# A change to a kernel

A Trainium2 kernel in raw Bass. Each change is traced through the code before it is run; then its result is given, and at the end why.

## The inputs

From the reference program:

~~~python
kernel_name = 'mk_adj_preln_d4_adj_r2_6800c9'
~~~

The reference program's inputs, by name, type and shape:

~~~text
x: float32 [64, 128, 128]
adj: float32 [64, 128, 128]
nodemask: float32 [64, 128]
L0_gnn_weight: float32 [5, 128, 128]
L0_gnn_w_ih: float32 [384, 128]
L0_gnn_w_hh: float32 [384, 128]
L0_gnn_b_ih: float32 [384]
L0_gnn_b_hh: float32 [384]
L1_gnn_theta: float32 [128, 128]
L1_gnn_W_h: float32 [128, 128]
L1_gnn_W_t: float32 [128, 128]
L1_gnn_b_t: float32 [128]
L2_gnn_W1: float32 [5, 128, 256]
L2_gnn_b1: float32 [5, 256]
L2_gnn_W2: float32 [5, 256, 128]
L2_gnn_b2: float32 [5, 128]
L2_gnn_fusion_w: float32 [5]
L3_gnn_W: float32 [128, 128]
L3_gnn_b: float32 [128]
~~~

## The kernel

This version passes the check below. Parts that the changes do not touch are left out, as marked.

~~~python
import concourse.bass as bass
from concourse import mybir
from contextlib import ExitStack
LN_EPS = 1e-5
QUAD = 4
QUADS = 4
LAYERS = 5
GROUP_RUNS = [[(0, 25)], [(0, 9)], [(0, 1), (9, 15)], [(6, 9), (12, 15)], [(3, 6), (9, 12)]]
GROUP_GRAPHS = [4, 8, 16, 16, 16]
ZONE = 25
def graph_stack(nc, x, adj, nodemask, conv_w, w_ih, w_hh, b_ih, b_hh, theta, W_h, W_t, b_t,
                W1, b1, W2, b2, fusion_w, W3, b3, out):
    f32, f32r = mybir.dt.float32, mybir.dt.float32r
    ALU, ACT, AX = mybir.AluOpType, mybir.ActivationFunctionType, mybir.AxisListType
    B, N, D = x.shape
    RG = QUAD * QUADS
    HALF = RG // 2
    ROUNDS = B // RG
    STEPS = LAYERS * QUADS
    PRODUCED = STEPS + QUADS
# ... lines 21 to 24 left out
    TILES = [(g, t * G, G, G * SIZE[g]) for g, G in enumerate(GROUP_GRAPHS) for t in range(RG // G)]
    TILES.sort(key=lambda tile: tile[1] + tile[2])
    NT = len(TILES)
    ctx = ExitStack()
    with ctx:
# ... lines 30 to 32 left out
        ident = sb("ident", [128, 128])
        neg_half, neg_one, eps_ln, eps_deg = (sb(n, [128, RG]) for n in ("neg_half", "neg_one", "eps_ln", "eps_deg"))
        top_ones = sb("top_ones", [128, 128])
        gmask = [sb(f"gmask{g}", [128, GROUP_GRAPHS[g]]) for g in range(NG)]
        mask_nat = sb("mask_nat", [B, 128])
        w3T = sb("w3T", [128, 128])
# ... lines 39 to 44 left out
        bt_bc, b3_bc = sb("bt_bc", [128, 128]), sb("b3_bc", [128, 128])
# ... lines 46 to 51 left out
        x_res = sb("x_res", [128, RG, 128])
        edge = sb("edge", [128, RG, 128])
        adjT = sb("adjT", [128, RG, 128])
        adjTI = sb("adjTI", [128, RG, 128])
# ... lines 56 to 59 left out
        norm1, dis, dis_mask = sb("norm1", [128, RG]), sb("dis", [128, RG]), sb("dis_mask", [128, RG])
# ... lines 61 to 66 left out
        xn = sb("xn", [128, RG, 128])
        hT = sb("hT", [128, RG, 128])
# ... lines 69 to 74 left out
        gr, gz, rh, pre, gn, hd, zd = ([sb(f"{n}{i}", [128, 512]) for i in range(2)]
# ... lines 76 to 83 left out
        normT = sb("normT", [128, NT, 128])
        packed = sb("packed", [128, NT, 128])
        sup1 = sb("sup1", [128, 2, E])
        hid = sb("hid", [128, 2, EH, 128])
# ... lines 88 to 94 stand in the diff
        bank += [ctx.enter_context(nc.psum_tensor(f"bank{i}", [128, 512], f32)) for i in (6, 7)]
        T_BANK, G_BANK, R_BANK, Z_BANK, H_BANK, I_BANK, A_BANK, B_BANK = bank
        sem = {n: ctx.enter_context(nc.semaphore(n)) for n in (
            "weights_loaded", "late_weights_loaded", "x_loaded", "adj_loaded", "rows_loaded", "stored",
# ... lines 99 to 114 left out
        for L in range(4):
            for n in ("stats", "mv", "var", "pow", "rstd", "xn", "turned", "h"):
                sem[f"ln{L}_{n}"] = ctx.enter_context(nc.semaphore(f"ln{L}_{n}"))
        def cols(q):
            return slice(q * QUAD, (q + 1) * QUAD)
        def per_graph(t, q):
            return t[:, cols(q)].unsqueeze(2).to_broadcast([128, QUAD, 128])
        def per_quad(t):
            return t[:].unsqueeze(1).to_broadcast([128, QUAD, 128])
        def quad(t):
            return t.rearrange("p (b d) -> p b d", b=QUAD)
        def turns(stages, units=QUADS):
            def turn_of(turn):
                for n in reversed(range(len(stages))):
                    if 0 <= turn - n < units and stages[n]:
                        stages[n](turn - n)
            return [lambda turn=turn: turn_of(turn) for turn in range(units + len(stages) - 1)]
        def pipelined(stages, units=QUADS):
            for turn in turns(stages, units):
                turn()
        def middle_layers(second_layer, turn_zone, grouped):
            begun = {ENDS: (), ENDS + 1: (0,), ENDS + 2: (1,), ENDS + 3: range(2, len(grouped))}
            for t in range(3, ENDS + QUADS):
                second_layer[t]()
                if t >= ENDS:
                    if turn_zone:
# ... lines 141 to 159 stand in the diff
                     for ra in range(len(GROUP_RUNS[g])) for ca in range(len(GROUP_RUNS[g]))]
        block = ctx.enter_context(nc.Block())
        @block.sync
        def _(sp):
# ... lines 164 to 176 left out
            def load_x(r):
                for b in range(0, RG, HALF):
                    sp.dma_start(x_in[:, b:b + HALF], x[bass.ds(r * RG + b, HALF)].rearrange("b n d -> n b d")
                                 ).then_inc(sem["x_loaded"], 16)
# ... lines 181 to 187 left out
            sp.dma_start(bih[:], b_ih.rearrange("(g c) -> c g", g=3)).then_inc(w, 16)
            sp.dma_start(bhh[:], b_hh.rearrange("(g c) -> c g", g=3)).then_inc(w, 16)
            sp.dma_start(fw[:], fusion_w.partition_broadcast(128)).then_inc(w, 16)
# ... lines 191 to 193 left out
            for i, t in enumerate((theta, W_h, W_t)):
                sp.dma_start(wl1[:, i * 128:(i + 1) * 128], t).then_inc(w, 16)
            sp.dma_start(bt_bc[:], b_t.partition_broadcast(128)).then_inc(w, 16)
            sp.dma_start(b3_bc[:], b3.partition_broadcast(128)).then_inc(w, 16)
            sp.dma_start(w1_sb[:], W1.rearrange("g d e -> d g e")).then_inc(w, 16)
            for g in range(NG):
# ... lines 200 to 227 stand in the diff
                for j in range(QUAD):
                    last = nc.tensor.transpose(dst[:, j * 128:(j + 1) * 128], adj_in[:, q * QUAD + j, :], ident[:])
# ... lines 230 to 233 left out
            def turn_first_norm(r, q):
                pe.wait_ge(sem["ln0_xn"], r * QUADS + q + 1)
# ... lines 236 to 242 stand in the diff
                pe.wait_ge(sem["adjT_ready"], r * QUADS + QUADS)
                pe.wait_ge(sem["blocks_ready"], r + 1)
                for k, (g, b0, G, n) in enumerate(TILES):
                    half, at = BLOCK_AT[k]
                    last = nc.tensor.transpose((A_BANK, B_BANK)[half][0:n, at:at + n], blocks[0:n, k, 0:n], ident[0:n, 0:n])
                last.then_inc(sem["blocks_turned"], 1)
            def turn_h(new, s):
                pe.wait_ge(sem["h_new"], new)
# ... lines 251 to 253 left out
            def aggregate(step, s):
                pe.wait_ge(sem["hn_ready"], step + 1)
                for j in range(QUAD):
                    last = nc.tensor.matmul(G_BANK[:, j * 128:(j + 1) * 128], hn[s % 2][:, j, :],
                                            edge[:, s * QUAD + j, :], start=True, stop=True)
                last.then_inc(sem["g_made"], 1)
            def split_matmul(dst, w_hi, w_lo, m_hi, m_lo, start, stop):
# ... lines 261 to 267 stand in the diff
                pe.wait_ge(sem["h_lo_new"], steps + n + 1)
                pe.wait_ge(sem["hb_ready"], steps + n + 1)
                split_matmul(H_BANK, whh_hi[:, 2, :], whh_lo[:, 2, :], h_hi[s][:], h_lo[s][:], True, True).then_inc(sem["gates_h"], 1)
                pe.wait_ge(sem["r_ready"], steps + n + 1)
# ... lines 272 to 277 stand in the diff
                ch, cl = wc_hi[:, layer, :], wc_lo[:, layer, :]
                split_matmul(R_BANK, ch[:, 0:128], cl[:, 0:128], g_hi[k][:], g_lo[k][:], False, True).then_inc(sem["gates_r"], 1)
                pe.wait_ge(sem["pre_ready"], steps + n + 1)
                split_matmul(I_BANK, ch[:, 256:384], cl[:, 256:384], g_hi[k][:], g_lo[k][:], True, True).then_inc(sem["gates_n"], 1)
# ... lines 282 to 286 left out
            pe.wait_ge(sem["h_new"], QUADS)
# ... lines 288 to 295 left out
            nc.tensor.transpose(bank[5][:, 256:256 + B], mask_nat[:], ident[0:B, 0:B]).then_inc(sem["w_turned"], 1)
            pe.wait_ge(sem["w_turned_read"], 1)
            for l in range(LAYERS):
                fold = nc.tensor.matmul(bank[(0, 1, 6, 7, 2)[l]][:, 0:384], convT[:, l, :],
# ... lines 300 to 306 stand in the diff
                    if q:
                        pe.wait_ge(sem[f"ln{L}_h"], quads + q)
                    for j in range(QUAD):
                        last = nc.tensor.transpose(dst[:, j * 128:(j + 1) * 128], xn[:, q * QUAD + j, :], ident[:])
                    last.then_inc(sem[f"ln{L}_turned"], 1)
                def turn_out(q):
                    pe.wait_ge(sem["h_new"], r * PRODUCED + STEPS + q + 1)
# ... lines 314 to 347 left out
                def l1_aggregate(q):
# ... lines 349 to 353 left out
                    for j in range(QUAD):
                        last = nc.tensor.matmul(G_BANK[:, j * 128:(j + 1) * 128], adjT[:, q * QUAD + j, :],
                                                f_hom[:, q % 2, j * 128:(j + 1) * 128], start=True, stop=True)
                    last.then_inc(sem["l1_agg"], 1)
                second_layer = turns([turn_out, None, lambda q: turn_norm(1, q, T_BANK), l1_linear, l1_aggregate,
# ... lines 359 to 375 stand in the diff
                    for j in range(QUAD):
                        b = q * QUAD + j
                        last = nc.tensor.transpose(T_BANK[:, b * ZONE:(b + 1) * ZONE], xn[0:ZONE, b, :],
                                                   ident[0:ZONE, 0:ZONE])
                    last.then_inc(sem["zone_turned"], 1)
                tiles = snap(pe, r * NT)
                def l2_support(k):
                    g, b0, G, n = TILES[k]
                    pe.wait_ge(sem["packed_ready"], tiles + k + 1)
                    nc.tensor.matmul(R_BANK[0:n, 0:E], packed[:, k, 0:n], w1_sb[:, g, :],
                                     start=True, stop=True).then_inc(sem["l2_sup1"], 1)
                def l2_hidden(k):
# ... lines 388 to 393 left out
                def l2_support2(k):
                    g, b0, G, n = TILES[k]
                    pe.wait_ge(sem["l2_hid_read"], tiles + k + 1)
# ... lines 397 to 400 left out
                def l2_conv2(k):
                    g, b0, G, n = TILES[k]
                    pe.wait_ge(sem["l2_sup2_read"], tiles + k + 1)
                    if k:
# ... lines 405 to 447 stand in the diff
                i = 0 if L == 0 else 1
                if graphs[0] == 0:
                    act.wait_ge(sem[f"ln{L}_rstd"], r * QUADS + q + 1)
                for j in graphs:
                    b = q * QUAD + j
                    last = nc.scalar.activation(dst[0:parts, j, :], src[0:parts, b, :], ACT.Relu,
                                                bias=shift[i][0:parts, b:b + 1], scale=rstd[i][0:parts, b:b + 1])
                if graphs[-1] == QUAD - 1:
# ... lines 456 to 462 stand in the diff
                                     ).then_inc(sem["adjT_ready"], 1)
            def read_blocks(r, tiles):
                if tiles[0] == 0:
# ... lines 466 to 478 left out
            def step_of(steps, n, following=True, early=(), late=()):
# ... lines 480 to 494 left out
                act.wait_ge(sem["pre_ready"], steps + n + 2)
# ... lines 496 to 498 left out
            for q in range(QUADS):
                first_h(0, q)
            act.wait_ge(sem["wc_made"], 1)
            for l in range(LAYERS):
# ... lines 503 to 509 stand in the diff
                    nc.scalar.activation(hT[:, cols(q), :], quad(T_BANK[:, :]), ACT.Copy).then_inc(sem[f"ln{L}_h"], 1)
                def l1_read_linear(q):
# ... lines 512 to 515 left out
                    nc.scalar.activation(f_hom[:, k, :], R_BANK[:], ACT.Copy).then_inc(sem["l1_f_hom"], 1)
                    act.wait_ge(sem["l1_gate_lin"], quads + q + 1)
                    nc.scalar.activation(gate_th[k][:], Z_BANK[:], ACT.Tanh, scale=0.5).then_inc(sem["l1_gate"], 1)
                def l1_exp(q):
# ... lines 520 to 525 left out
                    nc.scalar.activation(ex[k][:], quad(neg[k][:, :]), ACT.Exp, scale=-1.0).then_inc(sem["l1_exp"], 1)
                second_layer = turns([None, lambda q: norm_relu(1, r, q, x_res, xn[:, cols(q), :]),
                                      lambda q: turned_norm(1, q), l1_read_linear, None, l1_exp, None,
                                      lambda q: norm_relu(2, r, q, x_res, xn[:, cols(q), :], ZONE)])
# ... lines 530 to 543 stand in the diff
                for k in range(STEPS):
                    step_of(r * STEPS, k, k + 1 < STEPS, early[k], late[k])
                    if k >= 17:
                        second_layer[k - 17]()
                def pack_zone(q):
# ... lines 549 to 560 left out
                tiles = snap(act, r * NT)
                def read_support(k):
                    n = TILES[k][3]
                    act.wait_ge(sem["l2_sup1"], tiles + k + 1)
                    nc.scalar.activation(sup1[0:n, k % 2, :], R_BANK[0:n, 0:E], ACT.Copy).then_inc(sem["l2_sup1_read"], 1)
                def read_hidden(k):
                    g, b0, G, n = TILES[k]
                    act.wait_ge(sem["l2_hid"], tiles + k + 1)
                    for e in range(EH):
                        last = nc.scalar.activation(hid[:, k % 2, e, 0:n], Z_BANK[:, e * 128:e * 128 + n], ACT.Relu,
# ... lines 571 to 590 stand in the diff
            nc.gpsimd.memset(neg_one[:], -1.0)
            nc.gpsimd.memset(eps_ln[:], LN_EPS)
# ... lines 593 to 595 left out
            nc.gpsimd.memset(ident[:], 0.0).then_inc(sem["cleared"], 1)
# ... lines 597 to 602 left out
            pool.sem_inc(sem["stored"], 16)
            for n in ("hb_ready", "r_ready", "z_ready", "pre_ready"):
                pool.sem_inc(sem[n], 1)
            def power(L, r, q):
                c, i = cols(q), 0 if L == 0 else 1
                pool.wait_ge(sem[f"ln{L}_mv"], r * QUADS + q + 1)
                nc.gpsimd.tensor_tensor(var_eps[i][:, c], mv[i][:, c, 1], eps_ln[:, c], ALU.add)
                nc.gpsimd.tensor_tensor(neg_mean[i][:, c], mv[i][:, c, 0], neg_one[:, c], ALU.mult).then_inc(sem[f"ln{L}_var"], 1)
                pool.wait_ge(sem[f"ln{L}_var"], r * QUADS + q + 1)
                nc.gpsimd.tensor_tensor(rstd[i][:, c], var_eps[i][:, c], neg_half[:, c], ALU.pow).then_inc(sem[f"ln{L}_pow"], 1)
                pool.wait_ge(sem[f"ln{L}_pow"], r * QUADS + q + 1)
                nc.gpsimd.tensor_tensor(shift[i][:, c], neg_mean[i][:, c], rstd[i][:, c], ALU.mult).then_inc(sem[f"ln{L}_rstd"], 1)
            def group_power(r):
                pool.wait_ge(sem["group_safe"], r + 1)
                nc.gpsimd.tensor_tensor(deg_pow[:], deg_safe[:], neg_half[:, 0:NT], ALU.pow).then_inc(sem["group_pow"], 1)
            def low_half(new, s):
                pool.wait_ge(sem["h_hi_new"], new + 1)
                nc.gpsimd.tensor_tensor(h_lo[s][:], h[s][:], h_hi[s][:].bitcast(f32), ALU.subtract).then_inc(sem["h_lo_new"], 1)
            for q in range(QUADS):
# ... lines 622 to 628 stand in the diff
                def add_identity(q):
                    pool.wait_ge(sem["adjT_ready"], quads + q + 1)
                    nc.gpsimd.tensor_tensor(adjTI[:, cols(q), :], adjT[:, cols(q), :],
                                            per_quad(ident), ALU.add).then_inc(sem["adjTI_made"], 1)
                def second_layer_degrees():
                    pool.wait_ge(sem["degs"], r * QUADS + QUADS)
                    nc.gpsimd.tensor_tensor(degs1[:], deg1[:], eps_deg[:], ALU.add)
                    nc.gpsimd.tensor_scalar(degs3[:], deg3[:], 1.0, 1e-8, ALU.add, ALU.add).then_inc(sem["degs_eps"], 1)
                    pool.wait_ge(sem["degs_eps"], r + 1)
                    nc.gpsimd.tensor_tensor(norm1[:], degs1[:], neg_half[:], ALU.pow).then_inc(sem["norm1_ready"], 1)
                def last_layer_degrees():
                    nc.gpsimd.tensor_tensor(dis[:], degs3[:], neg_half[:], ALU.pow).then_inc(sem["dis_ready"], 1)
                    pool.wait_ge(sem["dis_ready"], r + 1)
                    nc.gpsimd.tensor_tensor(dis_mask[:], dis[:], mask_r[:], ALU.mult).then_inc(sem["norms"], 1)
                def scale_adjT(q):
                    pool.wait_ge(sem["norm1_ready"], r + 1)
                    nc.gpsimd.tensor_tensor(adjT[:, cols(q), :], adjT[:, cols(q), :], per_graph(norm1, q),
                                            ALU.mult).then_inc(sem["adjT_scaled"], 1)
                def scale_adjTI(q):
                    pool.wait_ge(sem["adjTI_made"], quads + q + 1)
                    nc.gpsimd.tensor_tensor(adjTI[:, cols(q), :], adjTI[:, cols(q), :], per_graph(dis, q),
                                            ALU.mult).then_inc(sem["adjTI_scaled"], 1)
                def clear_fused():
                    nc.gpsimd.memset(fused[:], 0.0).then_inc(sem["fused_zero"], 1)
                second_layer = turns([lambda q: power(1, r, q), None, None, None, None, None,
# ... lines 654 to 669 stand in the diff
                    if k < STEPS - QUADS:
                        low_half(r * STEPS + (QUADS + k), k % QUADS)
                    for piece in beside[k]:
# ... lines 673 to 686 stand in the diff
                i = 0 if L == 0 else 1
# ... lines 688 to 690 left out
            def mean_variance(L, r, q, parts=128):
                i = 0 if L == 0 else 1
                dve.wait_ge(sem[f"ln{L}_stats"], r * QUADS + q + 1)
                pause(dve, "dve_passed")
                for j in range(QUAD):
                    last = nc.vector.bn_aggr(mv[i][0:parts, q * QUAD + j, :], stats[i][0:parts, q * QUAD + j, :])
                last.then_inc(sem[f"ln{L}_mv"], 1)
            def norm_stats(L, r, q, src, parts=128):
                graph_stats(L, q, src, parts)
                mean_variance(L, r, q, parts)
            def edges(r, q):
                if q == 0:
                    dve.wait_ge(sem["adj_loaded"], r * 32 + 32)
                nc.vector.tensor_scalar(edge[:, cols(q), :], adj_in[:, cols(q), :], 0.0, None,
                                        ALU.not_equal).then_inc(sem["edge_ready"], 1)
            def degrees_abs(q):
                nc.vector.tensor_reduce(out=deg1[:, cols(q)], in_=adj_in[:, cols(q), :], op=ALU.add, axis=AX.X,
                                        apply_absolute_value=True)
            def degrees(r, q):
                nc.vector.tensor_reduce(out=deg3[:, cols(q)], in_=adj_in[:, cols(q), :], op=ALU.add, axis=AX.X
                                        ).then_inc(sem["degs"], 1)
                if q == QUADS - 1:
                    dve.wait_ge(sem["degs"], r * QUADS + QUADS)
                    dve.sem_inc(sem["adj_in_free"], 1)
# ... lines 715 to 724 left out
            def group_norms(r):
                dve.wait_ge(sem["group_pow"], r + 1)
                nc.vector.tensor_tensor(dinv[:], deg_pow[:], deg_some[:], ALU.mult).then_inc(sem["group_sum"], 1)
                dve.wait_ge(sem["group_sum"], 3 * r + 3)
# ... lines 729 to 745 left out
            def split_h(new, s):
                dve.wait_ge(sem["h_new"], new + 1)
                nc.vector.tensor_copy(h_hi[s][:], h[s][:]).then_inc(sem["h_hi_new"], 1)
# ... lines 749 to 752 left out
            def step_of(steps, new, n, following=True, beside=()):
# ... lines 754 to 772 left out
                nc.vector.scalar_tensor_tensor(h[s][:], zd[k][:], 0.5, gn[k][:], ALU.mult, ALU.add).then_inc(sem["h_new"], 1)
# ... lines 774 to 809 left out
            dve.wait_ge(sem["dve_setup"], 2)
# ... lines 811 to 817 stand in the diff
                        dve.wait_ge(sem["x_loaded"], r * 32 + 64)
                    graph_stats(0, q, x_in)
                def l1_residual(q):
# ... lines 821 to 831 left out
                    norm_stats(1, r, q, x_res)
                def l1_gate(q):
                    k = q % 2
                    het = (H_BANK, I_BANK)[k]
                    if q == 0:
                        dve.wait_ge(sem["norm1_ready"], r + 1)
                        dve.wait_ge(sem["norms"], r + 1)
                    dve.wait_ge(sem["l1_gate"], quads + q + 1)
                    dve.wait_ge(sem["l1_agg"], quads + q + 1)
                    nc.vector.tensor_tensor(quad(agg_n[k][:, :]), quad(G_BANK[:, :]), per_graph(norm1, q), ALU.mult
                                            ).then_inc(sem["l1_agg_n"], 1)
# ... lines 843 to 853 left out
                def l1_finish(q):
                    k = q % 2
                    dve.wait_ge(sem["l1_exp"], quads + q + 1)
                    nc.vector.scalar_tensor_tensor(gated[k][:], mix[k][:], 0.0, ex[k][:, :, :].rearrange("p b d -> p (b d)"),
                                                   ALU.max, ALU.add).then_inc(sem["l1_elu"], 1)
                    dve.wait_ge(sem["l1_elu"], quads + q + 1)
                    nc.vector.scalar_tensor_tensor(x_res[:, cols(q), :], quad(gated[k][:, :]), -1.0, x_res[:, cols(q), :],
                                                   ALU.add, ALU.add).then_inc(sem["l1_out"], 1)
# ... lines 862 to 879 stand in the diff
                    for piece in after[k]:
                        piece()
                tiles = snap(dve, r * NT)
                def read_support2(k):
                    n = TILES[k][3]
                    dve.wait_ge(sem["l2_sup2"], tiles + k + 1)
                    nc.vector.tensor_copy(sup2[0:n, k % 2, :], H_BANK[0:n, 0:128]).then_inc(sem["l2_sup2_read"], 1)
                def add_group(k):
                    g, b0, G, n = TILES[k]
                    dve.wait_ge(sem["l2_conv2"], tiles + k + 1)
                    nc.vector.tensor_scalar(conv2[:, k % 2, 0:n], I_BANK[:, 0:n], b2_sb[:, g:g + 1], 0.0,
                                            ALU.add, ALU.max).then_inc(sem["l2_conv2_read"], 1)
                    dve.wait_ge(sem["l2_conv2_read"], tiles + k + 1)
                    if k:
                        dve.wait_ge(sem["l2_added"], tiles + k)
# ... lines 895 to 897 left out
                    for a, b in GROUP_RUNS[g]:
                        dst = fused[:, a:b, b0:b0 + G]
                        last = nc.vector.scalar_tensor_tensor(
                            dst, conv2[:, k % 2, m0 * G:(m0 + b - a) * G].rearrange("d (n b) -> d n b", b=G),
                            fshare[:, g:g + 1], dst, ALU.mult, ALU.add)
# ... lines 903 to 930 stand in the diff
def kernel(**inputs):
# ... lines 932 to 945 left out
~~~

## The check

Each version is built for the chip and then run in the instruction-level simulator with its race detector on. The run must end, and the outputs must be finite and agree with the reference within bounds. A version can fail by a data race, a semaphore race, a deadlock, NaN or inf, wrong values, a read of memory that it has not written, or a refusal by the build. The simulator fills memory that was never written with NaN and refuses most reads of bytes that still belong to an earlier tile.

## Change 1, to the kernel above

~~~diff
--- before.py
+++ after.py
@@ -88,7 +88,8 @@
         sup2 = sb("sup2", [128, 2, 128])
         conv2 = sb("conv2", [128, 2, 128])
         fused = sb("fused", [128, ZONE, RG])
-        y, scaled = zd, hd
+        y = [hT[:, q * QUAD:(q + 1) * QUAD, :] for q in range(QUADS)]
+        scaled = [packed[:, 4 * i:4 * i + QUAD, :] for i in range(2)]
         bank = [ctx.enter_context(nc.psum_tensor(f"bank{i}", [128, 512], f32)) for i in range(2)]
         quad_bank = ctx.enter_context(nc.psum_tensor("quad_bank", [128, 4, 512], f32))
         bank += [quad_bank[:, i, :] for i in range(4)]
@@ -141,19 +142,26 @@
                         turn_zone(t - ENDS)
                     for u in begun[t]:
                         grouped[u]()
+        def both(first, second):
+            def work():
+                first()
+                second()
+            return work
         def pause(engine, passed):
             engine.sem_inc(sem[passed], 1)
         def snap(engine, value):
             return value if isinstance(value, int) else engine.snap(value)
         def every_round(engine, work):
-            with engine.Fori(0, ROUNDS - 1) as r:
-                work(r, True)
-            work(ROUNDS - 1, False)
+            work(0, False, True)
+            with engine.Fori(1, ROUNDS - 1) as r:
+                work(r, True, True)
+            work(ROUNDS - 1, True, False)
         BLOCK_AT, used = [], [0, 0]
         for _, _, _, n in TILES:
             half = 0 if used[0] + n <= 512 else 1
             BLOCK_AT.append((half, used[half]))
             used[half] += n
+        LAST_LAYER_STEPS = 11
         ENDS = 7
         N_EARLY, N_LATE = 8, 13
         row_loads = [(g, t, ra, ca) for g in range(NG) for t in range(RG // GROUP_GRAPHS[g])
@@ -200,28 +208,35 @@
                 sp.dma_start(w2_sb[:, g], W2[g].rearrange("(k e) d -> e k d", k=EH)).then_inc(w, 16)
             sp.dma_start(b2_sb[:], b2.rearrange("g d -> d g")).then_inc(w, 16)
             sp.dma_start(b1_sb[:], b1.rearrange("g (k e) -> e g k", k=EH)).then_inc(w, 16)
-            def round_of_transfers(r, following):
+            def store_round(done):
+                for q in range(QUADS):
+                    sp.wait_ge(sem["out_ready"], done * QUADS + (q + 1 - QUADS))
+                    sp.dma_start(out[bass.ds(done * RG + (q * QUAD - RG), QUAD)].rearrange("b n d -> n b d"),
+                                 x_res[:, cols(q), :]).then_inc(sem["stored"], 16)
+            def round_of_transfers(r, before, following):
+                if following:
+                    sp.wait_ge(sem["ln0_xn"], r * QUADS + QUADS)
+                    load_x(r + 1)
+                if before:
+                    store_round(r)
                 sp.wait_ge(sem["stored"], r * (16 * QUADS) + 16)
                 for b in range(0, RG, HALF):
                     sp.dma_start(x_res[:, b:b + HALF], x[bass.ds(r * RG + b, HALF)].rearrange("b n d -> n b d")
                                  ).then_inc(sem["x_res_loaded"], 16)
                 if following:
-                    sp.wait_ge(sem["ln0_xn"], r * QUADS + QUADS)
-                    load_x(r + 1)
                     sp.wait_ge(sem["adj_in_free"], 2 * r + 2)
                     load_adjacency(r + 1)
                     sp.wait_ge(sem["rows_free"], r + 1)
                     load_rows(r + 1)
-                for q in range(QUADS):
-                    sp.wait_ge(sem["out_ready"], r * QUADS + q + 1)
-                    sp.dma_start(out[bass.ds(r * RG + q * QUAD, QUAD)].rearrange("b n d -> n b d"),
-                                 x_res[:, cols(q), :]).then_inc(sem["stored"], 16)
             every_round(sp, round_of_transfers)
+            store_round(ROUNDS)
             sp.wait_ge(sem["stored"], 16 + 16 * QUADS * ROUNDS)
         @block.tensor
         def _(pe):
-            def turn_adjacency(r, q):
+            def turn_adjacency(r, q, before):
                 dst = (A_BANK, B_BANK)[q % 2]
+                if before and q < 2:
+                    pe.wait_ge(sem["l3_y" if q == 0 else "l3_scaled"], r * QUADS)
                 pe.wait_ge(sem["adj_loaded"], r * 32 + 32)
                 if q >= 2:
                     pe.wait_ge(sem["adjT_ready"], r * QUADS + q - 1)
@@ -236,7 +251,7 @@
                 if q >= 2:
                     pe.wait_ge(sem["h_new"], r * PRODUCED + q - 1)
                 for j in range(QUAD):
-                    last = nc.tensor.transpose((H_BANK, I_BANK)[q % 2][:, j * 128:(j + 1) * 128],
+                    last = nc.tensor.transpose((A_BANK, B_BANK)[q % 2][:, j * 128:(j + 1) * 128],
                                                xn0[:, q * QUAD + j, :], ident[:])
                 last.then_inc(sem["ln0_turned"], 1)
             def turn_blocks(r):
@@ -261,7 +276,7 @@
                 nc.tensor.matmul(dst[:], w_hi, m_hi, start=start, stop=False)
                 nc.tensor.matmul(dst[:], w_lo, m_hi, start=False, stop=False)
                 return nc.tensor.matmul(dst[:], w_hi, m_lo, start=False, stop=stop)
-            def step_of(steps, new, n, following=True):
+            def step_of(steps, new, n, following=True, middle=None):
                 s, layer, k = n % QUADS, n // QUADS, n % 2
                 if following:
                     turn_h(new + n + 2, (n + 1) % QUADS)
@@ -272,6 +287,8 @@
                 split_matmul(R_BANK, whh_hi[:, 0, :], whh_lo[:, 0, :], h_hi[s][:], h_lo[s][:], True, False)
                 pe.wait_ge(sem["z_ready"], steps + n + 1)
                 split_matmul(Z_BANK, whh_hi[:, 1, :], whh_lo[:, 1, :], h_hi[s][:], h_lo[s][:], True, False)
+                if middle:
+                    middle()
                 pe.wait_ge(sem["g_lo_ready"], steps + n + 1)
                 if following:
                     aggregate(steps + n + 1, (n + 1) % QUADS)
@@ -300,7 +317,55 @@
                                         wihT[:, :, :].rearrange("e g c -> e (g c)"), start=True, stop=True)
             fold.then_inc(sem["wc_made"], 1)
             pe.wait_ge(sem["setup_done"], 1)
-            def round_of_products(r, following):
+            def last_layer(done):
+                middle, after = [None] * STEPS, [None] * STEPS
+                def number(q):
+                    return done * QUADS + (q + 1 - QUADS)
+                def back(q):
+                    if q == 0:
+                        pe.wait_ge(sem["l2_added"], done * NT)
+                    else:
+                        pe.wait_ge(sem["l2_out"], number(q - 1))
+                    for j in range(QUAD):
+                        last = nc.tensor.transpose(A_BANK[0:ZONE, j * 128:(j + 1) * 128], fused[:, :, q * QUAD + j], ident[:])
+                    last.then_inc(sem["l2_back"], 1)
+                def turn(q):
+                    pe.wait_ge(sem["ln3_xn"], number(q))
+                    if q:
+                        pe.wait_ge(sem["ln3_h"], number(q - 1))
+                    for j in range(QUAD):
+                        last = nc.tensor.transpose(B_BANK[:, j * 128:(j + 1) * 128], xn[:, q * QUAD + j, :], ident[:])
+                    last.then_inc(sem["ln3_turned"], 1)
+                def linear(q):
+                    pe.wait_ge(sem["ln3_h"], number(q))
+                    if q:
+                        pe.wait_ge(sem["l3_y"], number(q - 1))
+                    else:
+                        pe.wait_ge(sem["l2_out"], number(QUADS - 1))
+                    for j in range(QUAD):
+                        nc.tensor.matmul(A_BANK[:, j * 128:(j + 1) * 128], hT[:, q * QUAD + j, :], w3T[:],
+                                         start=True, stop=False)
+                        last = nc.tensor.matmul(A_BANK[:, j * 128:(j + 1) * 128], top_ones[:], b3_bc[:],
+                                                start=False, stop=True)
+                    last.then_inc(sem["l3_lin"], 1)
+                def aggregate_last(q):
+                    pe.wait_ge(sem["l3_y"], number(q))
+                    if q:
+                        pe.wait_ge(sem["l3_scaled"], number(q - 1))
+                    else:
+                        pe.wait_ge(sem["adjTI_scaled"], number(QUADS - 1))
+                        pe.wait_ge(sem["ln3_h"], number(QUADS - 1))
+                    for j in range(QUAD):
+                        last = nc.tensor.matmul(B_BANK[:, j * 128:(j + 1) * 128], adjTI[:, q * QUAD + j, :], y[q][:, j, :],
+                                                start=True, stop=True)
+                    last.then_inc(sem["l3_agg"], 1)
+                for q in range(QUADS):
+                    after[q] = lambda q=q: back(q)
+                    middle[3 + q] = lambda q=q: turn(q)
+                    after[4 + q] = lambda q=q: linear(q)
+                    middle[7 + q] = lambda q=q: aggregate_last(q)
+                return middle, after
+            def round_of_products(r, before, following):
                 quads = snap(pe, r * QUADS)
                 def turn_norm(L, q, dst):
                     pe.wait_ge(sem[f"ln{L}_xn"], quads + q + 1)
@@ -359,17 +424,19 @@
                                       None, None, None])
                 pe.wait_ge(sem["h_new"], r * PRODUCED + QUADS)
                 pe.wait_ge(sem["edge_ready"], quads + QUADS)
+                if before:
+                    pe.wait_ge(sem["l2_conv2_read"], r * NT)
                 turn_h(r * PRODUCED + 1, 0)
                 aggregate(r * STEPS, 0)
-                beside = [None] * STEPS
+                middle, after = last_layer(r) if before else ([None] * STEPS, [None] * STEPS)
                 for q in range(QUADS):
-                    beside[1 + q] = lambda q=q: turn_adjacency(r, q)
-                beside[15] = lambda: turn_blocks(r)
-                beside[17:] = second_layer[0:3]
+                    after[10 + q] = lambda q=q: turn_adjacency(r, q, before)
+                after[15] = lambda: turn_blocks(r)
+                after[17:] = second_layer[0:3]
                 for k in range(STEPS):
-                    step_of(r * STEPS, r * PRODUCED, k, following=k + 1 < STEPS)
-                    if beside[k]:
-                        beside[k]()
+                    step_of(r * STEPS, r * PRODUCED, k, k + 1 < STEPS, middle[k])
+                    if after[k]:
+                        after[k]()
                 def turn_zone(q):
                     pe.wait_ge(sem["ln2_xn"], quads + q + 1)
                     pause(pe, "pe_passed")
@@ -405,43 +472,17 @@
                         pe.wait_ge(sem["l2_conv2_read"], tiles + k)
                     nc.tensor.matmul(I_BANK[:, 0:n], sup2[0:n, k % 2, :], normT[0:n, k, 0:n],
                                      start=True, stop=True).then_inc(sem["l2_conv2"], 1)
-                middle_layers(second_layer, turn_zone, turns([l2_support, l2_hidden, l2_support2, l2_conv2], NT))
-                pe.wait_ge(sem["l2_added"], tiles + NT)
-                def l3_back(q):
-                    if q >= 2:
-                        pe.wait_ge(sem["l2_out"], quads + q - 1)
-                    for j in range(QUAD):
-                        last = nc.tensor.transpose((A_BANK, B_BANK)[q % 2][0:ZONE, j * 128:(j + 1) * 128],
-                                                   fused[:, :, q * QUAD + j], ident[:])
-                    last.then_inc(sem["l2_back"], 1)
-                def l3_linear(q):
-                    pe.wait_ge(sem["ln3_h"], quads + q + 1)
-                    if q:
-                        pe.wait_ge(sem["l3_y"], quads + q)
-                    for j in range(QUAD):
-                        nc.tensor.matmul(G_BANK[:, j * 128:(j + 1) * 128], hT[:, q * QUAD + j, :], w3T[:],
-                                         start=True, stop=False)
-                        last = nc.tensor.matmul(G_BANK[:, j * 128:(j + 1) * 128], top_ones[:], b3_bc[:],
-                                                start=False, stop=True)
-                    last.then_inc(sem["l3_lin"], 1)
-                def l3_aggregate(q):
-                    pe.wait_ge(sem["l3_y"], quads + q + 1)
-                    if q == 0:
-                        pe.wait_ge(sem["l2_out"], quads + QUADS)
-                        pe.wait_ge(sem["adjTI_scaled"], quads + QUADS)
-                    if q >= 2:
-                        pe.wait_ge(sem["out_ready"], quads + q - 1)
-                    for j in range(QUAD):
-                        last = nc.tensor.matmul((A_BANK, B_BANK)[q % 2][:, j * 128:(j + 1) * 128],
-                                                adjTI[:, q * QUAD + j, :], y[q % 2][:, j * 128:(j + 1) * 128],
-                                                start=True, stop=True)
-                    last.then_inc(sem["l3_agg"], 1)
-                def turn_norms(q):
-                    turn_norm(3, q, T_BANK)
-                    if following:
-                        turn_first_norm(r + 1, q)
-                pipelined([l3_back, None, turn_norms, l3_linear, l3_aggregate])
+                grouped = turns([l2_support, l2_hidden, l2_support2, l2_conv2], NT)
+                if following:
+                    for q in range(QUADS):
+                        grouped[4 + q] = both(grouped[4 + q], lambda q=q: turn_first_norm(r + 1, q))
+                middle_layers(second_layer, turn_zone, grouped)
             every_round(pe, round_of_products)
+            middle, after = last_layer(ROUNDS)
+            for k in range(LAST_LAYER_STEPS):
+                for piece in (middle[k], after[k]):
+                    if piece:
+                        piece()
         @block.scalar
         def _(act):
             def norm_relu(L, r, q, src, dst, parts=128, graphs=range(QUAD)):
@@ -456,7 +497,7 @@
                     last.then_inc(sem[f"ln{L}_xn"], 1)
             def first_h(r, q):
                 act.wait_ge(sem["ln0_turned"], r * QUADS + q + 1)
-                nc.scalar.activation(h[q][:], (H_BANK, I_BANK)[q % 2][:], ACT.Copy).then_inc(sem["h_new"], 1)
+                nc.scalar.activation(h[q][:], (A_BANK, B_BANK)[q % 2][:], ACT.Copy).then_inc(sem["h_new"], 1)
             def read_adjacency(r, q):
                 act.wait_ge(sem["adj_turned"], r * QUADS + q + 1)
                 nc.scalar.activation(adjT[:, cols(q), :], quad((A_BANK, B_BANK)[q % 2][:, :]), ACT.Copy
@@ -503,7 +544,24 @@
                 nc.scalar.activation(wc_hi[:, l, :], bank[(0, 1, 6, 7, 2)[l]][:, 0:384], ACT.Copy).then_inc(sem["wc_hi_made"], 1)
             act.wait_ge(sem["dve_setup"], 1)
             nc.scalar.activation(fexp[:], fw[:], ACT.Exp, bias=fmax[:]).then_inc(sem["fexp_done"], 1)
-            def round_of_activations(r, following):
+            def last_layer(done):
+                early, late = [()] * STEPS, [()] * STEPS
+                def normalise(q, graphs):
+                    norm_relu(3, done - 1, q, x_res, xn[:, cols(q), :], graphs=graphs)
+                def read_norm(q):
+                    act.wait_ge(sem["ln3_turned"], done * QUADS + (q + 1 - QUADS))
+                    nc.scalar.activation(hT[:, cols(q), :], quad(B_BANK[:, :]), ACT.Copy).then_inc(sem["ln3_h"], 1)
+                def read_linear(q):
+                    act.wait_ge(sem["l3_lin"], done * QUADS + (q + 1 - QUADS))
+                    nc.scalar.activation(y[q], quad(A_BANK[:, :]), ACT.Copy).then_inc(sem["l3_y"], 1)
+                for q in range(QUADS):
+                    early[2 + q] += (lambda q=q: normalise(q, range(0, 2)),)
+                    late[3 + q] = (lambda q=q: read_norm(q),)
+                    early[5 + q] += (lambda q=q: read_linear(q),)
+                for q in range(QUADS):
+                    late[2 + q] += (lambda q=q: normalise(q, range(2, 4)),)
+                return early, late
+            def round_of_activations(r, before, following):
                 quads = snap(act, r * QUADS)
                 def turned_norm(L, q):
                     act.wait_ge(sem[f"ln{L}_turned"], quads + q + 1)
@@ -530,14 +588,14 @@
                 turned_h(r * STEPS, 0)
                 aggregate_hi(r * STEPS, 0)
                 turned_h(r * STEPS + 1, 1)
-                early, late = [()] * STEPS, [()] * STEPS
+                early, late = last_layer(r) if before else ([()] * STEPS, [()] * STEPS)
                 for q in range(QUADS):
-                    early[2 + q] = (lambda q=q: read_adjacency(r, q),)
+                    early[11 + q] += (lambda q=q: read_adjacency(r, q),)
                 if following:
                     for b in range(RG):
                         def norm_graph(q=b // QUAD, j=b % QUAD):
                             norm_relu(0, r + 1, q, x_in, xn0[:, cols(q), :], graphs=[j])
-                        (late if b % 2 else early)[6 + b // 2] = (norm_graph,)
+                        (late if b % 2 else early)[7 + b // 2] += (norm_graph,)
                 for i in range(3):
                     part = range(NT * i // 3, NT * (i + 1) // 3)
                     (late if i % 2 else early)[16 + i // 2] = (lambda part=part: read_blocks(r, part),)
@@ -571,20 +629,16 @@
                                                     bias=b1_sb[:, g, e:e + 1])
                     last.then_inc(sem["l2_hid_read"], 1)
                 act.wait_ge(sem["late_weights_loaded"], 16 * N_LATE)
-                middle_layers(second_layer, pack_zone, turns([read_support, read_hidden, None, None], NT))
-                def normalise(q):
-                    norm_relu(3, r, q, x_res, xn[:, cols(q), :])
-                def read_norms(q):
-                    turned_norm(3, q)
-                    if following:
-                        first_h(r + 1, q)
-                def l3_read_linear(q):
-                    act.wait_ge(sem["l3_lin"], quads + q + 1)
-                    if q >= 2:
-                        act.wait_ge(sem["l3_agg"], quads + q - 1)
-                    nc.scalar.activation(y[q % 2][:], G_BANK[:], ACT.Copy).then_inc(sem["l3_y"], 1)
-                pipelined([None, normalise, read_norms, l3_read_linear])
+                grouped = turns([read_support, read_hidden, None, None], NT)
+                if following:
+                    for q in range(QUADS):
+                        grouped[5 + q] = both(grouped[5 + q], lambda q=q: first_h(r + 1, q))
+                middle_layers(second_layer, pack_zone, grouped)
             every_round(act, round_of_activations)
+            early, late = last_layer(ROUNDS)
+            for k in range(LAST_LAYER_STEPS):
+                for piece in early[k] + late[k]:
+                    piece()
         @block.gpsimd
         def _(pool):
             nc.gpsimd.memset(neg_half[:], -0.5)
@@ -622,7 +676,7 @@
                 power(0, 0, q)
             for q in range(QUADS):
                 low_half(q, q)
-            def round_of_small_work(r, following):
+            def round_of_small_work(r, before, following):
                 quads = snap(pool, r * QUADS)
                 def mask_of_round():
                     nc.gpsimd.tensor_copy(mask_r[:], mask_all[:, bass.ds(r * RG, RG)]).then_inc(sem["mask_round"], 1)
@@ -654,16 +708,16 @@
                                       lambda q: power(2, r, q)])
                 beside = [()] * STEPS
                 for q in range(QUADS):
+                    if before:
+                        beside[q] = (lambda q=q: power(3, r - 1, q),)
                     if following:
-                        beside[q] = (lambda q=q: power(0, r + 1, q),)
-                    beside[4 + q] = (lambda q=q: add_identity(q),)
-                beside[8] = (mask_of_round, lambda: group_power(r), second_layer_degrees)
-                beside[9] = (last_layer_degrees,)
-                beside[10] = (lambda: scale_adjT(0),)
-                beside[11] = tuple(lambda q=q: scale_adjT(q) for q in (1, 2, 3))
-                beside[12] = tuple(lambda q=q: scale_adjTI(q) for q in (0, 1))
-                beside[13] = tuple(lambda q=q: scale_adjTI(q) for q in (2, 3))
-                beside[14] = (clear_fused,)
+                        beside[4 + q] = (lambda q=q: power(0, r + 1, q),)
+                    beside[11 + q] = (lambda q=q: add_identity(q), lambda q=q: scale_adjT(q))
+                beside[8] = (mask_of_round, lambda: group_power(r))
+                beside[9] = (second_layer_degrees,)
+                if before:
+                    beside[10] = (lambda: pool.wait_ge(sem["out_ready"], r * QUADS),)
+                beside[15] = (clear_fused,)
                 for k in range(3):
                     beside[17 + k] = (second_layer[k],)
                 for k in range(STEPS):
@@ -673,14 +727,15 @@
                         piece()
                 for turn in second_layer[3:]:
                     turn()
+                last_layer_degrees()
                 if following:
-                    pipelined([lambda q: power(3, r, q), None, None,
-                               lambda q: low_half(r * STEPS + (STEPS + q), q)])
-                    pool.wait_ge(sem["out_ready"], quads + QUADS)
-                else:
                     for q in range(QUADS):
-                        power(3, r, q)
+                        low_half(r * STEPS + (STEPS + q), q)
+                for q in range(QUADS):
+                    scale_adjTI(q)
             every_round(pool, round_of_small_work)
+            for q in range(QUADS):
+                power(3, ROUNDS - 1, q)
         @block.vector
         def _(dve):
             def graph_stats(L, q, src, parts=128):
@@ -811,7 +866,28 @@
             nc.vector.reciprocal(finv[:], fsum[:]).then_inc(sem["dve_setup"], 1)
             dve.wait_ge(sem["dve_setup"], 3)
             nc.vector.tensor_scalar(fshare[:], fexp[:], finv[:], None, ALU.mult)
-            def round_of_elementwise(r, following):
+            def last_layer(done):
+                after = [()] * STEPS
+                def grouped_residual(q):
+                    dve.wait_ge(sem["l2_back"], done * QUADS + (q + 1 - QUADS))
+                    nc.vector.tensor_tensor(x_res[0:ZONE, cols(q), :], quad(A_BANK[:, :])[0:ZONE],
+                                            x_res[0:ZONE, cols(q), :], ALU.add).then_inc(sem["l2_out"], 1)
+                    dve.wait_ge(sem["l2_out"], done * QUADS + (q + 1 - QUADS))
+                    norm_stats(3, done - 1, q, x_res)
+                def finish(q):
+                    dve.wait_ge(sem["l3_agg"], done * QUADS + (q + 1 - QUADS))
+                    if q == 0:
+                        dve.wait_ge(sem["norms"], done)
+                    nc.vector.tensor_tensor(scaled[q % 2], quad(B_BANK[:, :]), per_graph(dis_mask, q),
+                                            ALU.mult).then_inc(sem["l3_scaled"], 1)
+                    dve.wait_ge(sem["l3_scaled"], done * QUADS + (q + 1 - QUADS))
+                    nc.vector.scalar_tensor_tensor(x_res[:, cols(q), :], scaled[q % 2], 0.0, x_res[:, cols(q), :],
+                                                   ALU.max, ALU.add).then_inc(sem["out_ready"], 1)
+                for q in range(QUADS):
+                    after[q] = (lambda q=q: grouped_residual(q),)
+                    after[7 + q] = (lambda q=q: finish(q),)
+                return after
+            def round_of_elementwise(r, before, following):
                 quads = snap(dve, r * QUADS)
                 def next_stats(q):
                     if q == 0:
@@ -862,18 +938,20 @@
                     dve.wait_ge(sem["l1_out"], quads + q + 1)
                     norm_stats(2, r, q, x_res, ZONE)
                 second_layer = turns([l1_residual, None, None, None, l1_gate, None, l1_finish, None])
-                gap, after = [()] * STEPS, [()] * STEPS
+                gap, after = [()] * STEPS, last_layer(r) if before else [()] * STEPS
                 for q in range(QUADS):
+                    if not before:
+                        gap[q], after[q] = (lambda q=q: degrees_abs(q),), (lambda q=q: degrees(r, q),)
                     if following:
-                        gap[q], after[q] = (lambda q=q: next_stats(q),), (lambda q=q: mean_variance(0, r + 1, q),)
-                    gap[4 + q], after[4 + q] = (lambda q=q: degrees_abs(q),), (lambda q=q: degrees(r, q),)
+                        gap[4 + q] = (lambda q=q: next_stats(q),)
+                        after[4 + q] += (lambda q=q: mean_variance(0, r + 1, q),)
                 gap[8] = (lambda: group_degrees(r),)
-                after[9] = (lambda: group_norms(r),)
+                after[9] += (lambda: group_norms(r),)
                 for half in range(2):
                     gap[10 + half] = (lambda half=half: group_blocks(r, half),)
                     gap[12 + half] = (lambda half=half: group_identity(r, half),)
                 for k in range(3):
-                    after[17 + k] = (second_layer[k],)
+                    after[17 + k] += (second_layer[k],)
                 aggregate_lo(r * STEPS, 0)
                 for k in range(STEPS):
                     step_of(r * STEPS, r * PRODUCED, k, k + 1 < STEPS, gap[k])
@@ -903,28 +981,18 @@
                         m0 += b - a
                     last.then_inc(sem["l2_added"], 1)
                 dve.wait_ge(sem["late_weights_loaded"], 16 * N_LATE)
-                middle_layers(second_layer, None, turns([None, None, read_support2, add_group], NT))
-                def l2_residual(q):
-                    dve.wait_ge(sem["l2_back"], quads + q + 1)
-                    nc.vector.tensor_tensor(x_res[0:ZONE, cols(q), :], quad((A_BANK, B_BANK)[q % 2][:, :])[0:ZONE],
-                                            x_res[0:ZONE, cols(q), :], ALU.add).then_inc(sem["l2_out"], 1)
-                    dve.wait_ge(sem["l2_out"], quads + q + 1)
-                    norm_stats(3, r, q, x_res)
-                    if following:
-                        edges(r + 1, q)
-                def l3_split(q):
-                    if following:
-                        split_h(r * PRODUCED + (PRODUCED + q), q)
-                def l3_finish(q):
-                    k = q % 2
-                    dve.wait_ge(sem["l3_agg"], quads + q + 1)
-                    nc.vector.tensor_tensor(quad(scaled[k][:, :]), quad((A_BANK, B_BANK)[k][:, :]), per_graph(dis_mask, q),
-                                            ALU.mult).then_inc(sem["l3_scaled"], 1)
-                    dve.wait_ge(sem["l3_scaled"], quads + q + 1)
-                    nc.vector.scalar_tensor_tensor(x_res[:, cols(q), :], quad(scaled[k][:, :]), 0.0, x_res[:, cols(q), :],
-                                                   ALU.max, ALU.add).then_inc(sem["out_ready"], 1)
-                pipelined([l2_residual, None, None, l3_split, l3_finish])
+                grouped = turns([None, None, read_support2, add_group], NT)
+                if following:
+                    for q in range(QUADS):
+                        grouped[2 + q] = both(grouped[2 + q], lambda q=q: edges(r + 1, q))
+                        grouped[2 + 2 * q] = both(grouped[2 + 2 * q], lambda q=q: degrees_abs(q))
+                        grouped[3 + 2 * q] = both(grouped[3 + 2 * q], lambda q=q: degrees(r + 1, q))
+                        grouped[6 + q] = both(grouped[6 + q], lambda q=q: split_h(r * PRODUCED + (PRODUCED + q), q))
+                middle_layers(second_layer, None, grouped)
             every_round(dve, round_of_elementwise)
+            for pieces in last_layer(ROUNDS):
+                for piece in pieces:
+                    piece()
 _INS = ['x', 'adj', 'nodemask', 'L0_gnn_weight', 'L0_gnn_w_ih', 'L0_gnn_w_hh', 'L0_gnn_b_ih', 'L0_gnn_b_hh',
         'L1_gnn_theta', 'L1_gnn_W_h', 'L1_gnn_W_t', 'L1_gnn_b_t', 'L2_gnn_W1', 'L2_gnn_b1', 'L2_gnn_W2',
         'L2_gnn_b2', 'L2_gnn_fusion_w', 'L3_gnn_W', 'L3_gnn_b']
~~~

### Trace

1. The diff, hunk by hunk.
 - Buffers: `y` becomes four quads of `hT`; `scaled` becomes `packed[:, 0:4]` and `packed[:, 4:8]`.
 - Helpers: `both` is added; `every_round` becomes round 0 (`before=False`), a loop from 1, then the last round (`following=False`).
 - SP: `load_x` moves first; the stores of round r-1 move into round r (`out_ready`, `stored`, `x_res`).
 - PE: `turn_adjacency` waits on `l3_y`/`l3_scaled` and moves to steps 10..13. The first norm goes to A/B instead of H/I. `last_layer` (A_BANK, B_BANK) runs in steps 0..10 of the next round.
 - ACT: `first_h` reads A/B; norm 3, `ln3_h` and `l3_y` move to the next round; adjacency reads move to steps 11..14.
 - Pool: `power(3)` moves to beside[0..3]; `second_layer_degrees` to 9; adjTI work later; `last_layer_degrees` goes after all of `second_layer`.
 - DVE: `last_layer` in steps 0..3 and 7..10; degrees in step 0..3 of round 0 or in the previous round's `grouped`; `edges` and `split_h` in `grouped`.

2. List lengths. NT = 4+2+1+1+1 = 9, so each `grouped` has 9+3 = 12 entries. The largest index used is 9 (DVE `3 + 2 * q` and `6 + q` at q=3), so all are in range.

3. SP counts. Round 1: `store_round(1)` waits `out_ready` ≥ 4+(q+1-4) = q+1, i.e. 1..4. `stored` starts at 16 and gains 64, and the x_res load of round 1 waits for 1·64+16 = 80, after all four stores. After the last round the final wait is 16+64·ROUNDS. The counts agree.

4. Does A_BANK collide between the deferred layer and its neighbours? In round r, PE first waits `h_new` ≥ r·PRODUCED+4, so all four `first_h` reads of A/B are complete. `back(q)` for q>0 waits `l2_out`; `linear(0)` waits for `l2_out` of quad 3; `turn_adjacency` at q=0 waits `l3_y` ≥ 4r. A_BANK is ordered.

5. B_BANK: `turn(q)` waits the previous `ln3_h`; `aggregate_last(0)` waits `ln3_h` of quad 3; later ones wait `l3_scaled`; adjacency q=1 waits `l3_scaled` ≥ 4r. Ordered as well.

6. New homes of `y` and `scaled`. `y[q]` is written after `l3_lin`, which follows the matmuls that read that quad of `hT`; shape [128,4,128] matches `quad(A_BANK[:, :])`. `packed` of round r-1 is read by `l2_support`, well before PE reaches `l3_agg`, which DVE waits for before writing `scaled`. These are SBUF and legal for both engines.

7. Does the moved Pool work still reach its consumers in time? The order in the new Pool round is: steps 0..19, then

 `for turn in second_layer[3:]:` / `turn()`

 and only then `last_layer_degrees()`. That function makes `dis_mask` and is the printed place with `.then_inc(sem["norms"], 1)`. In the old code it ran at beside[9].

 Who waits on `norms`? The new `finish` waits `norms` ≥ done at q=0, in the following round. But DVE `l1_gate` also has, at q=0:

 `dve.wait_ge(sem["norm1_ready"], r + 1)` / `dve.wait_ge(sem["norms"], r + 1)`

 Is that line altered by the diff? The DVE hunk at old 811 begins at new 866 (offset 55) and grows 7 lines to 28, offset 76. The next hunk is old 862, new 938, offset 76. Nothing changes between them, so the wait in `l1_gate` remains.

8. Can Pool get to `last_layer_degrees` before `l1_gate(0)` passes? Take round 0.
 - Pool's `second_layer` is `turns([lambda q: power(1, r, q), None, ..., lambda q: power(2, r, q)])`, and every turn is called before `last_layer_degrees`. The last stage includes `power(2, 0, 0)`, which waits `ln2_mv` ≥ 1.
 - `ln2_mv` is incremented by DVE in `mean_variance(2, ...)`, reached through `norm_stats(2, r, q, x_res, ZONE)`, after `dve.wait_ge(sem["l1_out"], quads + q + 1)`.
 - `l1_out` comes from DVE `l1_finish(0)`, two stages behind `l1_gate(0)` in DVE's own list `[l1_residual, None, None, None, l1_gate, None, l1_finish, None]`.
 - DVE sits at `l1_gate(0)` waiting for `norms` ≥ 1. No earlier round exists in round 0 to have raised it.
 So DVE needs Pool's `norms`, and Pool needs DVE's `ln2_mv`. Both are in-order instruction streams, so neither can go past.

9. Could another increment of `norms` break the cycle? The printed priming loop on Pool raises only `hb_ready`, `r_ready`, `z_ready`, `pre_ready`, and `stored` separately. Some setup lines are left out, but the old wait at `r + 1` matches one increment per round from `last_layer_degrees`. `norm1_ready` is not the obstacle: `second_layer_degrees` at beside[9] raises it in time.

10. Do the rest of the engines stop too? PE's later l2 tiles depend on `ln2_xn` through ACT, and ACT on `ln2_rstd` from Pool's `power(2)`. They stall behind the same pair. Everything before this point in round 0 (steps 0..19, `before=False`) has its producers: degrees in after[0..3], adjacency at 10..13, add and scale of adjT at 11..14, with no last layer.

11. Remaining places, briefly. `adj_in_free` reaches 2r+2 only with both parties of rounds 0..r, since `degrees(r+1)` needs the load it gates. `first_h(r+1)` and `turn_first_norm` count (r+1)·PRODUCED+q-1 consistently. Neither adds an earlier failure.

12. Weighing: bank sharing and buffer aliasing close by their waits. The `norms` wait kept in `l1_gate`, against the move of its producer behind `power(2)`, forms a cycle on every schedule, in round 0, before any deferred last layer runs. The forecast is a deadlock between VectorE and GpSimd.

Verdict before the run: it deadlocks (chance of passing: 3 in 100).

### Result

The version deadlocked.

~~~text
DeadlockException: Deadlock detected!
simulate(): machine quiescent with 19 timeline(s) still parked — deadlock:
  core 0 I-1158: parked on SemWait { wait: SyncWait { sync_type: semaphore, id: 169, ant_name: Some("l1_diff"), wait_mode: sem_ge_imm, wait_value: Some(1), wait_reg: None }, receive_overhead_ns: 12 }
  core 0 I-4208: parked on SemWait { wait: SyncWait { sync_type: semaphore, id: 171, ant_name: Some("l1_mix"), wait_mode: sem_ge_imm, wait_value: Some(1), wait_reg: None }, receive_overhead_ns: 8 }
  core 0 I-5551: parked on SemWait { wait: SyncWait { sync_type: semaphore, id: 212, ant_name: Some("ln2_mv"), wait_mode: sem_ge_imm, wait_value: Some(1), wait_reg: None }, receive_overhead_ns: 35 }
[cut]
~~~

## Trying a fix

Steps 7 and 8 found this fault. The `ln2_mv` wait for 1 is Pool's `power(2, 0, 0)`; the `l1_diff` and `l1_mix` waits likely depend on left-out lines of `l1_gate`, behind its `norms` wait. The list is cut. One repair is to raise `norms` before those turns, after `beside[10]` protects `dis_mask`.

~~~diff
--- before.py
+++ after.py
@@ -726,7 +726,7 @@
                     for piece in beside[k]:
                         piece()
+                last_layer_degrees()
                 for turn in second_layer[3:]:
                     turn()
-                last_layer_degrees()
                 if following:
                     for q in range(QUADS):
~~~

After the step loop Pool raises `norms` with no wait on VectorE, so `l1_gate` passes and `ln2_mv` can follow. `dis_mask` is overwritten only after the `out_ready` wait of `beside[10]`, hence after the previous round's `finish`. No count changes. The deferred last layer, never reached in the failing run, may still hide a race or a wait in left-out lines, but its printed bank and buffer orders hold, so a pass is likelier. Chance of passing: 77 in 100.

The patched version passed the check.

The run confirms that raising `norms` before the remaining turns ends the deadlock, and that no second fault stood behind it in the simulator; the patched version was not run on a chip. It cures the fault and gives up only the late place of `last_layer_degrees()`. The dependence of `l1_diff` and `l1_mix` on left-out lines was a guess. The printed part of the message does not show VectorE's `norms` wait; it shows Pool's side of the cycle, and the pass of the patched version bears out the other side. Another place to mend may be the `norms` wait in `l1_gate`, which guards no printed read there; the left-out lines of `l1_gate` may hold a read that it guards.

## Why change 1 failed

The rule comes from the code: each engine runs its own program in order, so a wait hangs if its only increment lies behind something that the waiting engine itself produces only after that wait. In the older kernel Pool ran `last_layer_degrees()` at `beside[9]`, ahead of every second-layer turn, which protected the wait in `l1_gate`. A chip would hang too (not run): the Trainium skill's hang guide names unsatisfiable semaphore waits as a usual cause.

The trace in hindsight. The forecast was right. Steps 7 and 8 decided it: the offsets 55 and 76 recount correctly, so the wait in `l1_gate` survives unchanged, and `l1_finish` is two stages after `l1_gate`. The 9 tiles, 12 `grouped` entries, top index 9 and `stored` value 80 all recount. Step 9 partly rested on left-out setup lines; the pass once the increment comes ahead of the remaining turns settles that doubt. Step 11 on `adj_in_free` also leaned on an unprinted second increment; the patched version's pass shows no failure there in the simulator.

To carry over. When a producer is moved later in one engine's program, list every remaining wait on its semaphore, unchanged lines included, and check that nothing now ahead of the producer depends on work behind such a wait.
